# A change to a kernel

A Trainium2 kernel in Tile for eight cores. Each change is traced through the code before it is run; then its result is given, and at the end why.

## The reference

~~~python
import numpy as np
import jax
import jax.numpy as jnp
def _softmax(x, axis=-1):
    return jax.nn.softmax(x, axis=axis)
def _gelu(x):
    return jax.nn.gelu(x, approximate=True)
def _silu(x):
    return jax.nn.silu(x)
def _sigmoid(x):
    return jax.nn.sigmoid(x)
def _layernorm(x, axis=-1, eps=1e-05):
    m = jnp.mean(x, axis=axis, keepdims=True)
    v = jnp.var(x, axis=axis, keepdims=True)
    return (x - m) / jnp.sqrt(v + eps)
def _scatter_add(tgt, idx, src, axis=0):
    return tgt.at[idx].add(src)
def _segment_sum(src, seg, n):
    return jax.ops.segment_sum(src, seg, n)
kernel_name = 'mk_xattn_seq_d1_seqx_r4_28c815'
def setup_float32(seed: int=0):
    np.random.seed(seed)
    _w = jnp.asarray
    def _rec_inputs():
        import jax
        import jax.numpy as jnp
        _rk = jax.random.key(0)
        x = -0.0002928 + 1 * jax.random.normal(jax.random.fold_in(_rk, 1), (128, 128, 256), jnp.float32)
        _lenS = 128 - jax.random.randint(jax.random.fold_in(_rk, 7), (128,), 0, max(1, 128 // 4) + 1, jnp.int32)
        _lenS2 = 128 - jax.random.randint(jax.random.fold_in(_rk, 8), (128,), 0, max(1, 128 // 4) + 1, jnp.int32)
        _ctx_1024P = jax.random.normal(jax.random.fold_in(_rk, 11), (128, 16, 256), jnp.float32)
        _ctx_1024c = jax.random.dirichlet(jax.random.fold_in(_rk, 511), 0.3 * jnp.ones((16,), jnp.float32), (128, 128))
        _ctx_1024t = jnp.einsum('bsk,bkd->bsd', _ctx_1024c, _ctx_1024P)
        _ctx_1024t = _ctx_1024t * jax.lax.rsqrt(jnp.mean(jnp.square(_ctx_1024t)) + 1e-12) * 0.953939
        ctx_1024 = -1.39393e-06 + 0.999914 * (_ctx_1024t + 0.3 * jax.random.normal(jax.random.fold_in(_rk, 611), (128, 128, 256), jnp.float32))
        return (x, ctx_1024)
    x, ctx_1024 = _rec_inputs()
    def _L0_xattn_setup():
        import jax, jax.numpy as jnp
        import numpy as np
        D_MODEL = 256
        N_HEADS = 16
        D_K = D_MODEL // N_HEADS
        D_FF = 1024
        B, S = (2, 512)
        LN_EPS = 1e-05
        NEG_INF = -1e+30
        def layer_norm(x, g, b):
            mu = jnp.mean(x, axis=-1, keepdims=True)
            var = jnp.mean(jnp.square(x - mu), axis=-1, keepdims=True)
            return (x - mu) * jax.lax.rsqrt(var + LN_EPS) * g + b
        key = jax.random.key(0)
        ks = jax.random.split(key, 16)
        sd = 0.02
        inp = {'query': jax.random.normal(ks[0], (B, S, D_MODEL), jnp.float32), 'key': jax.random.normal(ks[1], (B, S, D_MODEL), jnp.float32), 'values': jax.random.normal(ks[2], (B, S, D_MODEL), jnp.float32), 'Wq': jax.random.normal(ks[3], (D_MODEL, D_MODEL), jnp.float32) * sd, 'bq': jnp.zeros((D_MODEL,), jnp.float32), 'Wk': jax.random.normal(ks[4], (D_MODEL, D_MODEL), jnp.float32) * sd, 'bk': jnp.zeros((D_MODEL,), jnp.float32), 'Wv': jax.random.normal(ks[5], (D_MODEL, D_MODEL), jnp.float32) * sd, 'bv': jnp.zeros((D_MODEL,), jnp.float32), 'Wo': jax.random.normal(ks[6], (D_MODEL, D_MODEL), jnp.float32) * sd, 'bo': jnp.zeros((D_MODEL,), jnp.float32), 'ln1_g': jnp.ones((D_MODEL,), jnp.float32), 'ln1_b': jnp.zeros((D_MODEL,), jnp.float32), 'W1': jax.random.normal(ks[7], (D_MODEL, D_FF), jnp.float32) * sd, 'b1': jnp.zeros((D_FF,), jnp.float32), 'W2': jax.random.normal(ks[8], (D_FF, D_MODEL), jnp.float32) * sd, 'b2': jnp.zeros((D_MODEL,), jnp.float32), 'ln2_g': jnp.ones((D_MODEL,), jnp.float32), 'ln2_b': jnp.zeros((D_MODEL,), jnp.float32), 'mask': 0}
        return inp
    _L0_xattn_all = _L0_xattn_setup()
    _L0_xattn_in = {k: v for k, v in _L0_xattn_all.items() if k in ('Wq', 'bq', 'Wk', 'bk', 'Wv', 'bv', 'Wo', 'bo', 'ln1_g', 'ln1_b', 'W1', 'b1', 'W2', 'b2', 'ln2_g', 'ln2_b')}
    del _L0_xattn_all
    return {'x': x, 'ctx_1024': ctx_1024, 'L0_xattn_Wq': _L0_xattn_in['Wq'], 'L0_xattn_bq': _L0_xattn_in['bq'], 'L0_xattn_Wk': _L0_xattn_in['Wk'], 'L0_xattn_bk': _L0_xattn_in['bk'], 'L0_xattn_Wv': _L0_xattn_in['Wv'], 'L0_xattn_bv': _L0_xattn_in['bv'], 'L0_xattn_Wo': _L0_xattn_in['Wo'], 'L0_xattn_bo': _L0_xattn_in['bo'], 'L0_xattn_ln1_g': _L0_xattn_in['ln1_g'], 'L0_xattn_ln1_b': _L0_xattn_in['ln1_b'], 'L0_xattn_W1': _L0_xattn_in['W1'], 'L0_xattn_b1': _L0_xattn_in['b1'], 'L0_xattn_W2': _L0_xattn_in['W2'], 'L0_xattn_b2': _L0_xattn_in['b2'], 'L0_xattn_ln2_g': _L0_xattn_in['ln2_g'], 'L0_xattn_ln2_b': _L0_xattn_in['ln2_b']}
def reference_float32(x, ctx_1024, L0_xattn_Wq, L0_xattn_bq, L0_xattn_Wk, L0_xattn_bk, L0_xattn_Wv, L0_xattn_bv, L0_xattn_Wo, L0_xattn_bo, L0_xattn_ln1_g, L0_xattn_ln1_b, L0_xattn_W1, L0_xattn_b1, L0_xattn_W2, L0_xattn_b2, L0_xattn_ln2_g, L0_xattn_ln2_b):
    import jax
    import jax.numpy as jnp
    def _L0_xattn_ref(query, key, values, Wq, bq, Wk, bk, Wv, bv, Wo, bo, ln1_g, ln1_b, W1, b1, W2, b2, ln2_g, ln2_b, mask):
        import jax, jax.numpy as jnp
        import numpy as np
        D_MODEL = 256
        N_HEADS = 16
        D_K = D_MODEL // N_HEADS
        D_FF = 1024
        B, S = (2, 512)
        LN_EPS = 1e-05
        NEG_INF = -1e+30
        def layer_norm(x, g, b):
            mu = jnp.mean(x, axis=-1, keepdims=True)
            var = jnp.mean(jnp.square(x - mu), axis=-1, keepdims=True)
            return (x - mu) * jax.lax.rsqrt(var + LN_EPS) * g + b
        b, s, d = query.shape
        q = (query @ Wq + bq).reshape(b, s, N_HEADS, D_K).transpose(0, 2, 1, 3)
        k = (key @ Wk + bk).reshape(b, s, N_HEADS, D_K).transpose(0, 2, 1, 3)
        v = (values @ Wv + bv).reshape(b, s, N_HEADS, D_K).transpose(0, 2, 1, 3)
        scores = jnp.einsum('bhqd,bhkd->bhqk', q, k) / jnp.sqrt(jnp.float32(D_K))
        i = jnp.arange(s)[:, None]
        j = jnp.arange(s)[None, :]
        allowed = j < i + mask
        scores = jnp.where(allowed, scores, NEG_INF)
        attn = jax.nn.softmax(scores, axis=-1)
        if mask == 0:
            attn = attn.at[:, :, 0, :].set(0.0)
        ctx = jnp.einsum('bhqk,bhkd->bhqd', attn, v)
        ctx = ctx.transpose(0, 2, 1, 3).reshape(b, s, d)
        attn_out = ctx @ Wo + bo
        x = layer_norm(query + attn_out, ln1_g, ln1_b)
        ffn = jax.nn.relu(x @ W1 + b1) @ W2 + b2
        out = layer_norm(x + ffn, ln2_g, ln2_b)
        return out
    x = _L0_xattn_ref(x, ctx_1024, ctx_1024, L0_xattn_Wq, L0_xattn_bq, L0_xattn_Wk, L0_xattn_bk, L0_xattn_Wv, L0_xattn_bv, L0_xattn_Wo, L0_xattn_bo, L0_xattn_ln1_g, L0_xattn_ln1_b, L0_xattn_W1, L0_xattn_b1, L0_xattn_W2, L0_xattn_b2, L0_xattn_ln2_g, L0_xattn_ln2_b, 0)
    return x
_drawn_inputs = setup_float32
def setup_float32(seed=0):
    import zlib
    import numpy as np
    out = dict(_drawn_inputs(seed))
    spreads = {'L0_xattn_bq': (0.0, 0.8),
     'L0_xattn_bk': (0.0, 0.8),
     'L0_xattn_bv': (0.0, 0.1),
     'L0_xattn_bo': (0.0, 0.1),
     'L0_xattn_ln1_g': (1.0, 0.2),
     'L0_xattn_ln1_b': (0.0, 0.1),
     'L0_xattn_b1': (0.0, 0.1),
     'L0_xattn_b2': (0.0, 0.1),
     'L0_xattn_ln2_g': (1.0, 0.2),
     'L0_xattn_ln2_b': (0.0, 0.1)}
    factors = {'L0_xattn_Wq': 8.0, 'L0_xattn_Wk': 8.0}
    for name, (base, spread) in spreads.items():
        noise = np.random.default_rng([zlib.crc32(name.encode()), seed]).standard_normal(out[name].shape)
        drawn = base * np.exp(spread * noise) if base else spread * noise
        out[name] = jnp.asarray(drawn.astype(out[name].dtype))
    for name, factor in factors.items():
        out[name] = (out[name] * factor).astype(out[name].dtype)
    return out
def setup_inputs():
    return {k: jnp.asarray(v).astype(jnp.bfloat16) for k, v in setup_float32(0).items()}
def reference(**inputs):
    out = reference_float32(**{k: v.astype(jnp.float32) for k, v in inputs.items()})
    return jax.tree.map(lambda v: v.astype(jnp.bfloat16), out)
~~~

## The kernel

This version passes the check below. Lines that stand in the diff are not repeated here, as marked.

~~~python
import numpy as np
import concourse.bass as bass
import concourse.tile as tile
from concourse import mybir
from concourse.libnrt import CoreAddress, get_dma_mask_from_physical, logical_to_physical_core_id
from concourse.masks import make_identity
F32 = mybir.dt.float32
BF = mybir.dt.bfloat16
I32 = mybir.dt.int32
ACT = mybir.ActivationFunctionType
OP = mybir.AluOpType
ET = mybir.EngineType
EPS = 1e-5
SHIFT = -12.0
P_ = "L0_xattn_"
NB = 16
GB = 4
NG = NB // GB
CHUNKS = [(0, 4), (4, 4), (8, 4), (12, 2), (14, 2)]
def input_shard_spec():
    ax = ("core_a", "core_b", "hbm")
    return {"x": (ax, None, None), "ctx_1024": (ax, None, None)}
def _peer(arm, rank):
    base = arm.logical - arm.logical % 8
    return CoreAddress.from_physical(logical_to_physical_core_id(base + rank, arm.node_id_4)), \
        logical_to_physical_core_id(base + rank, arm.node_id_4)
def kernel(tc, ins, outs):
    nc = tc.nc
    out = outs[0]
    x, c = ins["x"], ins["ctx_1024"]
    W = {k: ins[P_ + k] for k in ("Wq", "bq", "Wk", "bk", "Wv", "bv", "Wo", "bo", "ln1_g", "ln1_b",
                                  "W1", "b1", "W2", "b2", "ln2_g", "ln2_b")}
    from contextlib import ExitStack
    with ExitStack() as st:
        cons = st.enter_context(tc.sbuf_pool(name="cons", bufs=1))
# ... lines 36 to 42 stand in the diff
        wo = cons.tile([128, 2, 256], BF, name="wo")
        w1 = cons.tile([128, 2, 1024], BF, name="w1")
# ... lines 45 to 79 stand in the diff
        nc.gpsimd.iota(pidx[:], pattern=[[0, 1]], base=0, channel_multiplier=1)
        pbit = cons.tile([128, 1], I32, name="pbit")
        nc.vector.tensor_scalar(pbit[:], pidx[:], 16, None, OP.bitwise_and, OP.bypass)
        me = cons.tile([128, 1], F32, name="me")
# ... lines 84 to 114 stand in the diff
        for i, (s, n) in enumerate(CHUNKS):
            for b in range(s, s + n):
                chunk_of[b] = (i, b - s)
# ... lines 118 to 179 stand in the diff
                        for r2 in range(2):
                            rg = half * 2 + r2
                            kk = d["ke"] if par == 0 else d["ko"]
                            nc.tensor.matmul(s[:, rg, (t * 2 + par) * 128:(t * 2 + par + 1) * 128],
# ... lines 184 to 276 stand in the diff
                rank = arm.logical % 8
                tgt, tphys = _peer(arm, 0)
                if rank == 0:
                    if i == 0:
                        cc.wait_entry_barrier(synchronizes=[t[:] for t in recv])
                    total = 0
                    for r in range(1, 8):
                        _, ph = _peer(arm, r)
                        total += get_dma_mask_from_physical(ph, tphys).bit_count()
                    nc.sync.dma_start(out=out[s:s + n].rearrange("b s d -> s b d"), in_=ysend[i][:])
                    cc.wait_inc(cc.sems[i], total, acquire=[recv[i][:]])
                    for r in range(1, 8):
                        b0 = r * NB + s
                        nc.sync.dma_start(out=out[b0:b0 + n].rearrange("b s d -> s b d"),
                                          in_=recv[i][:, r - 1, :].rearrange("p (b d) -> p b d", b=n))
                else:
# ... lines 293 to 324 stand in the diff
~~~

## The check

Each version is built for the chip and then run in the instruction-level simulator with its race detector on. The run must end, and the outputs must be finite and agree with the reference within bounds. A version can fail by a data race, a semaphore race, a deadlock, NaN or inf, wrong values, a read of memory that it has not written, or a refusal by the build. The simulator fills memory that was never written with NaN and refuses most reads of bytes that still belong to an earlier tile. Tile gives a tile its slot at its first write; tiles of one tag take their slots in the order in which the code first writes them, while other ready work may be reordered; a deadlock over slots is found when the kernel is built.

## Change 1, to the kernel above

~~~diff
--- before.py
+++ after.py
@@ -36,7 +36,8 @@
         grp = st.enter_context(tc.sbuf_pool(name="grp", bufs=2))
         wk = st.enter_context(tc.sbuf_pool(name="wk", bufs=3))
         psS = st.enter_context(tc.psum_pool(name="psS", bufs=1))
-        ps = st.enter_context(tc.psum_pool(name="ps", bufs=4))
+        psY = st.enter_context(tc.psum_pool(name="psY", bufs=1))
+        ps = st.enter_context(tc.psum_pool(name="ps", bufs=3))
         wq = cons.tile([128, 2, 256], BF, name="wq")
         wkk = cons.tile([128, 2, 256], BF, name="wkk")
         wv = cons.tile([128, 2, 256], BF, name="wv")
@@ -45,35 +46,45 @@
         w2 = cons.tile([128, 8, 256], BF, name="w2")
         xs = [cons.tile([128, GB, 256], BF, name=f"xs{g}") for g in range(NG)]
         cs = [cons.tile([128, GB, 256], BF, name=f"cs{g}") for g in range(NG)]
-        prow = cons.tile([18, 128], BF, name="prow")
+        prow = cons.tile([14, 128], BF, name="prow")
         bvb = cons.tile([128, 256], BF, name="bvb")
         bob = cons.tile([128, 256], BF, name="bob")
         g2b = cons.tile([128, 256], BF, name="g2b")
         b2b = cons.tile([128, 256], BF, name="b2b")
-        b2l = cons.tile([1, 256], BF, name="b2l")
+        b2l = cons.tile([2, 256], BF, name="b2l")
+        def ldc(g):
+            nc.sync.dma_start(out=cs[g][:], in_=c[g * GB:(g + 1) * GB].rearrange("b s d -> s b d"))
         def ldx(g):
-            nc.sync.dma_start(out=cs[g][:], in_=c[g * GB:(g + 1) * GB].rearrange("b s d -> s b d"))
             nc.sync.dma_start(out=xs[g][:], in_=x[g * GB:(g + 1) * GB].rearrange("b s d -> s b d"))
+        def ldw(t, n):
+            nc.sync.dma_start(out=t[:], in_=W[n].rearrange("(t p) n -> p t n", p=128))
+        ldc(0)
+        ldw(wkk, "Wk")
         ldx(0)
-        for t, n in ((wkk, "Wk"), (wq, "Wq"), (wv, "Wv")):
-            nc.scalar.dma_start(out=t[:], in_=W[n].rearrange("(t p) n -> p t n", p=128))
+        ldw(wq, "Wq")
+        ldw(wv, "Wv")
         r = 0
         rows = {}
-        for n, k in (("bq", 2), ("bk", 2), ("ln1_g", 2), ("ln1_b", 2), ("b2", 2), ("b1", 8)):
-            nc.gpsimd.dma_start(out=prow[r:r + k, :], in_=W[n].rearrange("(t p) -> t p", p=128))
+        for n, k in (("bq", 2), ("ln1_g", 2), ("ln1_b", 2), ("b1", 8)):
+            nc.scalar.dma_start(out=prow[r:r + k, :], in_=W[n].rearrange("(t p) -> t p", p=128))
             rows[n] = r
             r += k
-        nc.gpsimd.dma_start(out=bvb[:], in_=W["bv"].rearrange("(o n) -> o n", o=1).broadcast_to([128, 256]))
-        nc.gpsimd.dma_start(out=bob[:], in_=W["bo"].rearrange("(o n) -> o n", o=1).broadcast_to([128, 256]))
-        nc.sync.dma_start(out=wo[:], in_=W["Wo"].rearrange("(t p) n -> p t n", p=128))
+        nc.scalar.dma_start(out=bvb[:], in_=W["bv"].rearrange("(o n) -> o n", o=1).broadcast_to([128, 256]))
+        ldw(wo, "Wo")
+        nc.sync.dma_start(out=bob[:], in_=W["bo"].rearrange("(o n) -> o n", o=1).broadcast_to([128, 256]))
+        ldc(1)
         ldx(1)
-        nc.sync.dma_start(out=w1[:], in_=W["W1"].rearrange("(t p) n -> p t n", p=128))
-        nc.sync.dma_start(out=w2[:], in_=W["W2"].rearrange("(t p) n -> p t n", p=128))
-        nc.gpsimd.dma_start(out=g2b[:], in_=W["ln2_g"].rearrange("(o n) -> o n", o=1).broadcast_to([128, 256]))
-        nc.gpsimd.dma_start(out=b2b[:], in_=W["ln2_b"].rearrange("(o n) -> o n", o=1).broadcast_to([128, 256]))
-        nc.gpsimd.dma_start(out=b2l[:], in_=W["b2"].rearrange("(o n) -> o n", o=1))
+        ldw(w1, "W1")
+        ldw(w2, "W2")
+        nc.sync.dma_start(out=b2l[0:1, :], in_=W["ln1_b"].rearrange("(o n) -> o n", o=1))
+        nc.sync.dma_start(out=b2l[1:2, :], in_=W["b2"].rearrange("(o n) -> o n", o=1))
+        nc.sync.dma_start(out=g2b[:], in_=W["ln2_g"].rearrange("(o n) -> o n", o=1).broadcast_to([128, 256]))
+        nc.sync.dma_start(out=b2b[:], in_=W["ln2_b"].rearrange("(o n) -> o n", o=1).broadcast_to([128, 256]))
+        ldc(2)
         ldx(2)
+        ldc(3)
         ldx(3)
+        nc.scalar.preload_act_table_set("natural_log_exp_and_others")
         ident = cons.tile([128, 128], BF, name="ident")
         make_identity(nc, ident[:])
         pidx = cons.tile([128, 1], I32, name="pidx")
@@ -84,31 +95,38 @@
         mo = cons.tile([128, 1], F32, name="mo")
         nc.vector.tensor_scalar(me[:], pbit[:], 0, None, OP.is_equal, OP.bypass)
         nc.vector.tensor_scalar(mo[:], pbit[:], 0, None, OP.not_equal, OP.bypass)
-        floor = cons.tile([128, 1], F32, name="floor")
-        nc.vector.tensor_scalar(floor[:], pidx[:], 0, 1e-37, OP.is_equal, OP.max)
-        ones1 = cons.tile([1, 128], BF, name="ones1")
-        nc.vector.memset(ones1[:], 1.0)
+        ones2 = cons.tile([2, 128], BF, name="ones2")
+        nc.vector.memset(ones2[:], 1.0)
+        epst = cons.tile([128, 1], F32, name="epst")
+        nc.vector.memset(epst[:], EPS)
         shift = cons.tile([128, 1], F32, name="shift")
         nc.vector.memset(shift[:], SHIFT)
-        epst = cons.tile([128, 1], F32, name="epst")
-        nc.vector.memset(epst[:], EPS)
-        nc.scalar.preload_act_table_set("natural_log_exp_and_others")
         vx = cons.tile([128, NB, 16, 17], BF, name="vx")
-        nc.gpsimd.memset(vx[:, :, :, 16:17], 1.0)
-        sums = cons.tile([128, NB, 16], F32, name="sums")
-        pcp = ps.tile([128, 32], BF, name="pcp", tag="mm")
-        nc.tensor.transpose(pcp[:, 0:18], prow[:], ident[0:18, 0:18])
-        pc = cons.tile([128, 18], F32, name="pc")
-        nc.vector.tensor_copy(pc[:], pcp[:, 0:18])
+        nc.vector.memset(vx[:, :, :, 16:17], 1.0)
+        rsum = cons.tile([128, NB, 16], F32, name="rsum")
+        pc = cons.tile([128, 14], F32, name="pc")
         bq = pc[:, rows["bq"]:rows["bq"] + 2]
-        bk = pc[:, rows["bk"]:rows["bk"] + 2]
         g1 = pc[:, rows["ln1_g"]:rows["ln1_g"] + 2]
-        bb1 = pc[:, rows["ln1_b"]:rows["ln1_b"] + 2]
-        fb1 = pc[:, rows["b1"]:rows["b1"] + 8]
-        bke = cons.tile([128, 2], F32, name="bke")
-        bko = cons.tile([128, 2], F32, name="bko")
-        nc.vector.tensor_scalar(bke[:], bk, me[:], None, OP.mult, OP.bypass)
-        nc.vector.tensor_scalar(bko[:], bk, mo[:], None, OP.mult, OP.bypass)
+        fb1r = pc[:, rows["b1"]:rows["b1"] + 8]
+        pcb = cons.tile([128, 14], BF, name="pcb")
+        fb1 = cons.tile([128, 8], F32, name="fb1")
+        dg = cons.tile([128, 2, 128], BF, name="dg")
+        def setup_params():
+            pcp = ps.tile([128, 32], BF, name="pcp", tag="mm")
+            nc.tensor.transpose(pcp[:, 0:14], prow[:], ident[0:14, 0:14])
+            nc.vector.tensor_copy(pc[:], pcp[:, 0:14])
+            nc.vector.tensor_copy(pcb[:], pcp[:, 0:14])
+        def setup_ffn():
+            p = ps.tile([128, 8], F32, name="pb1", tag="mm")
+            lb = rows["ln1_b"]
+            for f in range(8):
+                for k in range(2):
+                    nc.tensor.matmul(p[:, f:f + 1], w1[:, k, f * 128:(f + 1) * 128], pcb[:, lb + k:lb + k + 1],
+                                     start=k == 0, stop=k == 1)
+            nc.vector.tensor_tensor(fb1[:], p[:], fb1r, OP.add)
+            for k in range(2):
+                nc.vector.tensor_scalar(dg[:, k, :], ident[:], g1[:, k:k + 1], None, OP.mult, OP.bypass)
+                nc.vector.tensor_scalar(w1[:, k, :], w1[:, k, :], g1[:, k:k + 1], None, OP.mult, OP.bypass)
         recv = [cons.tile([128, 7, n * 256], BF, name=f"recv{i}") for i, (s, n) in enumerate(CHUNKS)]
         ysend = [cons.tile([128, n, 256], BF, name=f"ysend{i}") for i, (s, n) in enumerate(CHUNKS)]
         chunk_of = {}
@@ -118,62 +136,91 @@
         cc = st.enter_context(tc.collective(replica_groups=[list(range(8))],
                                             shared_outs=[t[:] for t in recv], sems=len(CHUNKS)))
         G = [dict() for _ in range(NG)]
-        def p_transpose(g):
-            d = G[g]
-            d["cT"] = grp.tile([128, 2, GB * 128], BF, name="cT", tag="cT")
-            d["xT"] = grp.tile([128, 2, GB * 128], BF, name="xT", tag="xT")
-            for src, dst, eng in ((cs[g], d["cT"], nc.vector), (xs[g], d["xT"], nc.vector)):
-                for h in range(2):
-                    tp = ps.tile([128, 2, 256], BF, name="tp", tag="mm")
-                    for j in range(2):
-                        for t in range(2):
-                            nc.tensor.transpose(tp[:, t, j * 128:(j + 1) * 128],
-                                                src[:, h * 2 + j, t * 128:(t + 1) * 128], ident[:])
-                    eng.tensor_copy(dst[:, :, h * 256:(h + 1) * 256], tp[:])
-        def p_k(g):
-            d = G[g]
-            d["ke"] = grp.tile([128, 2, GB * 128], BF, name="ke", tag="ke")
-            d["ko"] = grp.tile([128, 2, GB * 128], BF, name="ko", tag="ko")
-            for t in range(2):
-                p = ps.tile([128, 512], F32, name="pk", tag="mm")
+        A = {}
+        T = {"pe": 0.0, "act": 0.0, "dve": 0.0}
+        def pe(cyc):
+            T["pe"] += cyc / 1.95
+        def use(eng, ns):
+            T[eng] = max(T[eng], T["pe"]) + ns
+        def pick(act_ns, dve_ns):
+            a = max(T["act"], T["pe"]) + act_ns
+            d = max(T["dve"], T["pe"]) + dve_ns
+            e = "act" if a < d else "dve"
+            use(e, act_ns if e == "act" else dve_ns)
+            return e
+        def i_tp(g, which, h):
+            d = G[g]
+            src = cs[g] if which == "cT" else xs[g]
+            if h == 0:
+                d[which] = grp.tile([128, 2, GB * 128], BF, name=which, tag=which)
+            tp = ps.tile([128, 2, 256], BF, name="tp", tag="mm")
+            for j in range(2):
+                for t in range(2):
+                    nc.tensor.transpose(tp[:, t, j * 128:(j + 1) * 128],
+                                        src[:, h * 2 + j, t * 128:(t + 1) * 128], ident[:])
+            pe(512)
+            use("dve", 340)
+            nc.vector.tensor_copy(d[which][:, :, h * 256:(h + 1) * 256], tp[:])
+        def i_k(g, t):
+            d = G[g]
+            if t == 0:
+                d["ke"] = grp.tile([128, 2, GB * 128], BF, name="ke", tag="ke")
+                d["ko"] = grp.tile([128, 2, GB * 128], BF, name="ko", tag="ko")
+            p = ps.tile([128, 512], F32, name="pk", tag="mm")
+            for k in range(2):
+                nc.tensor.matmul(p[:], wkk[:, k, t * 128:(t + 1) * 128], d["cT"][:, k, :], start=k == 0, stop=k == 1)
+            pe(1024)
+            use("act", 580)
+            use("dve", 660)
+            nc.scalar.activation(d["ke"][:, t, :], p[:], ACT.Copy, scale=me[:])
+            nc.vector.tensor_scalar(d["ko"][:, t, :], p[:], mo[:], None, OP.mult, OP.bypass)
+        def i_q(g, t):
+            d = G[g]
+            if t == 0:
+                d["q"] = grp.tile([128, 2, GB * 128], BF, name="q", tag="q")
+            p = ps.tile([128, 512], F32, name="pq", tag="mm")
+            for k in range(2):
+                nc.tensor.matmul(p[:], wq[:, k, t * 128:(t + 1) * 128], d["xT"][:, k, :], start=k == 0, stop=k == 1)
+            pe(1024)
+            if pick(580, 660) == "act":
+                nc.scalar.activation(d["q"][:, t, :], p[:], ACT.Identity, bias=bq[:, t:t + 1])
+            else:
+                nc.vector.tensor_scalar(d["q"][:, t, :], p[:], bq[:, t:t + 1], None, OP.add, OP.bypass)
+        def i_v(g, h):
+            d = G[g]
+            p = ps.tile([128, 2, 16, 16], F32, name="pv", tag="mm")
+            for j in range(2):
+                b = h * 2 + j
                 for k in range(2):
-                    nc.tensor.matmul(p[:], wkk[:, k, t * 128:(t + 1) * 128], d["cT"][:, k, :],
-                                     start=k == 0, stop=k == 1)
-                nc.scalar.activation(d["ke"][:, t, :], p[:], ACT.Identity, bias=bke[:, t:t + 1], scale=me[:])
-                nc.vector.tensor_scalar(d["ko"][:, t, :], p[:], mo[:], bko[:, t:t + 1], OP.mult, OP.add)
-        def p_q(g):
-            d = G[g]
-            d["q"] = grp.tile([128, 2, GB * 128], BF, name="q", tag="q")
-            for t in range(2):
-                p = ps.tile([128, 512], F32, name="pq", tag="mm")
-                for k in range(2):
-                    nc.tensor.matmul(p[:], wq[:, k, t * 128:(t + 1) * 128], d["xT"][:, k, :],
-                                     start=k == 0, stop=k == 1)
-                nc.scalar.activation(d["q"][:, t, :], p[:], ACT.Identity, bias=bq[:, t:t + 1])
-        def p_v(g):
-            d = G[g]
-            for h in range(2):
-                p = ps.tile([128, 2, 16, 16], F32, name="pv", tag="mm")
-                for j in range(2):
-                    b = h * 2 + j
-                    for k in range(2):
-                        nc.tensor.matmul(p[:, j].rearrange("p h e -> p (h e)"), d["cT"][:, k, b * 128:(b + 1) * 128],
-                                         wv[:, k, :], start=k == 0, stop=k == 1)
-                b0 = g * GB + h * 2
-                nc.vector.tensor_tensor(vx[:, b0:b0 + 2, :, 0:16], p[:],
-                                        bvb[:].rearrange("p (o h e) -> p o h e", o=1, h=16).broadcast_to([128, 2, 16, 16]), OP.add)
-        def p_xb(g):
+                    nc.tensor.matmul(p[:, j].rearrange("p h e -> p (h e)"), d["cT"][:, k, b * 128:(b + 1) * 128],
+                                     wv[:, k, :], start=k == 0, stop=k == 1)
+            pe(1024)
+            use("dve", 600)
+            b0 = g * GB + h * 2
+            nc.vector.tensor_tensor(vx[:, b0:b0 + 2, :, 0:16], p[:],
+                                    bvb[:].rearrange("p (o h e) -> p o h e", o=1, h=16).broadcast_to([128, 2, 16, 16]),
+                                    OP.add)
+        def i_xb(g):
             d = G[g]
             d["xb"] = grp.tile([128, GB, 256], BF, name="xb", tag="xb")
             nc.gpsimd.tensor_tensor(d["xb"][:], xs[g][:],
                                     bob[:].rearrange("p (o n) -> p o n", o=1).broadcast_to([128, GB, 256]), OP.add)
-        A = {}
-        def a_scores(b):
+        def p_items(g):
+            it = []
+            for which in ("cT", "xT"):
+                for h in range(2):
+                    it.append((512, lambda which=which, h=h: i_tp(g, which, h)))
+            for fn in (i_k, i_q, i_v):
+                for t in range(2):
+                    it.append((1024, lambda fn=fn, t=t: fn(g, t)))
+            it.append((0, lambda: i_xb(g)))
+            return it
+        def e_scores(b):
             g, j = divmod(b, GB)
             d = G[g]
             s = psS.tile([128, 4, 512], F32, name="s", tag="s")
             e = wk.tile([128, 4, 512], BF, name="e", tag="e")
-            A[b] = e
+            A[b] = dict(e=e, s=s)
             for half in range(2):
                 for t in range(2):
                     for par in range(2):
@@ -184,93 +231,154 @@
                                              kk[rg * 32:(rg + 1) * 32, t, j * 128:(j + 1) * 128],
                                              d["q"][rg * 32:(rg + 1) * 32, t, j * 128:(j + 1) * 128],
                                              start=True, stop=True, tile_position=(rg * 32, 0))
-                eh = e[:, half * 2:half * 2 + 2, :]
-                nc.scalar.activation(eh, s[:, half * 2:half * 2 + 2, :], ACT.Exp, bias=shift[:], scale=0.25)
-                nc.gpsimd.affine_select(out=eh.rearrange("p a (h q) -> p (a h) q", q=128),
-                                        in_=eh.rearrange("p a (h q) -> p (a h) q", q=128),
-                                        pattern=[[0, 8], [1, 128]], compare_op=OP.is_ge, fill=0.0,
-                                        base=-1, channel_multiplier=-1)
-        def a_av(b):
-            g, j = divmod(b, GB)
-            e = A.pop(b)
+            pe(1200)
+        def e_exp(b, half):
+            e, s = A[b]["e"], A[b]["s"]
+            eh = e[:, half * 2:half * 2 + 2, :]
+            use("act", 1000)
+            nc.scalar.activation(eh, s[:, half * 2:half * 2 + 2, :], ACT.Exp, bias=shift[:], scale=0.25)
+            nc.gpsimd.affine_select(out=eh.rearrange("p a (h q) -> p (a h) q", q=128),
+                                    in_=eh.rearrange("p a (h q) -> p (a h) q", q=128),
+                                    pattern=[[0, 8], [1, 128]], compare_op=OP.is_ge, fill=0.0,
+                                    base=-1, channel_multiplier=-1)
+        def e_av(b):
+            a = A[b]
+            e = a["e"]
             o = ps.tile([128, 16, 17], F32, name="o", tag="mm")
-            for h in range(16):
+            order = [h for half in range(2) for h in range(16) if (h % 8) // 4 == half]
+            for h in order:
                 t, rem = divmod(h, 8)
                 rg, par = divmod(rem, 2)
                 col = (t * 2 + par) * 128
                 nc.tensor.matmul(o[:, h, :], e[:, rg, col:col + 128], vx[:, b, h, :], start=True, stop=True)
-            nc.vector.tensor_scalar(sums[:, b, :].rearrange("p (h o) -> p h o", o=1), o[:, :, 16:17], floor[:], None,
-                                    OP.max, OP.bypass)
-            rs = wk.tile([128, 16], F32, name="rs", tag="rs")
-            nc.vector.reciprocal(rs[:], sums[:, b, :])
+            pe(850)
+            use("dve", 510)
+            rs = rsum[:, b, :].rearrange("p (h o) -> p h o", o=1)
+            nc.vector.tensor_scalar(rs, o[:, :, 16:17], 1e-30, None, OP.max, OP.bypass)
             cx = wk.tile([128, 16, 16], BF, name="cx", tag="cx")
-            nc.vector.tensor_tensor(cx[:], o[:, :, 0:16],
-                                    rs[:].rearrange("p (h o) -> p h o", o=1).broadcast_to([128, 16, 16]), OP.mult)
+            rr = wk.tile([128, 16, 1], F32, name="rr", tag="rr")
+            nc.vector.reciprocal(rr[:], rs)
+            nc.vector.tensor_tensor(cx[:], o[:, :, 0:16], rr[:].broadcast_to([128, 16, 16]), OP.mult)
+            a["cx"] = cx
+        def e_ctxT(b):
+            a = A[b]
             ctp = ps.tile([128, 2, 128], BF, name="ctp", tag="mm")
-            cxf = cx[:].rearrange("p h e -> p (h e)")
+            cxf = a["cx"][:].rearrange("p h e -> p (h e)")
             for t in range(2):
                 nc.tensor.transpose(ctp[:, t, :], cxf[:, t * 128:(t + 1) * 128], ident[:])
+            pe(256)
             ct = wk.tile([128, 2, 128], BF, name="ct", tag="ct")
-            nc.scalar.copy(ct[:], ctp[:])
+            use("dve", 200)
+            nc.vector.tensor_copy(ct[:], ctp[:])
+            a["ct"] = ct
+        def e_wo(b):
+            g, j = divmod(b, GB)
+            a = A[b]
             zp = ps.tile([128, 256], F32, name="zp", tag="mm")
             for t in range(2):
-                nc.tensor.matmul(zp[:], ct[:, t, :], wo[:, t, :], start=t == 0, stop=t == 1)
+                nc.tensor.matmul(zp[:], a["ct"][:, t, :], wo[:, t, :], start=t == 0, stop=t == 1)
+            pe(512)
+            use("dve", 750)
             z = wk.tile([128, 256], F32, name="z", tag="z")
             nc.vector.tensor_tensor(z[:], zp[:], G[g]["xb"][:, j, :], OP.add)
-            mv, rstd = ln_stats(z[:], "1")
+            bs = wk.tile([128, 6], F32, name="bs", tag="bs")
+            nc.vector.bn_stats(bs[:], z[:])
+            mv = wk.tile([128, 2], F32, name="mv", tag="mv")
+            nc.vector.bn_aggr(mv[:], bs[:])
+            a["z"], a["mv"] = z, mv
+        def e_rstd(b):
+            a = A[b]
+            a["rstd"] = rstd_of(a["mv"][:, 1:2], 1, "1")
+        def rstd_of(var, n, tg):
+            use("act", 300)
+            lv = wk.tile([128, n], F32, name="lv" + tg, tag="lv" + tg)
+            rstd = wk.tile([128, n], F32, name="rstd" + tg, tag="rstd" + tg)
+            nc.scalar.activation(lv[:], var, ACT.Ln, bias=epst[:])
+            nc.scalar.activation(rstd[:], lv[:], ACT.Exp, scale=-0.5)
+            return rstd
+        def e_xh(b):
+            a = A[b]
+            use("dve", 325)
             xh = wk.tile([128, 256], BF, name="xh", tag="xh")
-            nc.vector.tensor_scalar(xh[:], z[:], mv[:, 0:1], rstd[:], OP.subtract, OP.mult)
+            nc.vector.tensor_scalar(xh[:], a["z"][:], a["mv"][:, 0:1], a["rstd"][:], OP.subtract, OP.mult)
+            a["xh"] = xh
+        def e_x1T(b):
+            g, j = divmod(b, GB)
+            a = A.pop(b)
             xtp = ps.tile([128, 2, 128], BF, name="xtp", tag="mm")
             for t in range(2):
-                nc.tensor.transpose(xtp[:, t, :], xh[:, t * 128:(t + 1) * 128], ident[:])
+                nc.tensor.transpose(xtp[:, t, :], a["xh"][:, t * 128:(t + 1) * 128], ident[:])
+            pe(256)
             if j == 0:
                 G[g]["x1T"] = grp.tile([128, 2, GB * 128], BF, name="x1T", tag="x1T")
-            for t in range(2):
-                nc.scalar.activation(G[g]["x1T"][:, t, j * 128:(j + 1) * 128], xtp[:, t, :], ACT.Identity,
-                                     bias=bb1[:, t:t + 1], scale=g1[:, t:t + 1])
-        def ln_stats(z, n):
-            bs = wk.tile([128, 6], F32, name="bs" + n, tag="bs" + n)
-            nc.vector.bn_stats(bs[:], z)
-            mv = wk.tile([128, 2], F32, name="mv" + n, tag="mv" + n)
-            nc.vector.bn_aggr(mv[:], bs[:])
-            rstd = wk.tile([128, 1], F32, name="rstd" + n, tag="rstd" + n)
-            lv = wk.tile([128, 1], F32, name="lv" + n, tag="lv" + n)
-            nc.scalar.activation(lv[:], mv[:, 1:2], ACT.Ln, bias=epst[:])
-            nc.scalar.activation(rstd[:], lv[:], ACT.Exp, scale=-0.5)
-            return mv, rstd
-        def f_1(g, f0, f1):
-            d = G[g]
-            if f0 == 0:
+            dst = G[g]["x1T"][:, :, j * 128:(j + 1) * 128]
+            if pick(270, 200) == "act":
+                nc.scalar.copy(dst, xtp[:])
+            else:
+                nc.vector.tensor_copy(dst, xtp[:])
+        def i_f1(g, f, c0, cn):
+            d = G[g]
+            if f == 0 and c0 == 0:
                 d["h"] = grp.tile([128, 8, GB * 128], BF, name="h", tag="h")
-            for f in range(f0, f1):
-                p = ps.tile([128, 512], F32, name="pf", tag="mm")
-                for k in range(2):
-                    nc.tensor.matmul(p[:], w1[:, k, f * 128:(f + 1) * 128], d["x1T"][:, k, :],
-                                     start=k == 0, stop=k == 1)
-                if f % 2 == 0:
-                    nc.scalar.activation(d["h"][:, f, :], p[:], ACT.Relu, bias=fb1[:, f:f + 1])
-                else:
-                    nc.vector.tensor_scalar(d["h"][:, f, :], p[:], fb1[:, f:f + 1], 0.0, OP.add, OP.max)
-        def f_2(b):
+            p = ps.tile([128, 512], F32, name="pf", tag="mm")
+            for k in range(2):
+                nc.tensor.matmul(p[:, 0:cn], w1[:, k, f * 128:(f + 1) * 128], d["x1T"][:, k, c0:c0 + cn],
+                                 start=k == 0, stop=k == 1)
+            pe(2 * cn)
+            ho = d["h"][:, f, c0:c0 + cn]
+            if pick(145 + cn / 1.2, 125 + cn / 0.96) == "act":
+                nc.scalar.activation(ho, p[:, 0:cn], ACT.Relu, bias=fb1[:, f:f + 1])
+            else:
+                nc.vector.tensor_scalar(ho, p[:, 0:cn], fb1[:, f:f + 1], 0.0, OP.add, OP.max)
+        Y = {}
+        def i_f2a(b):
             g, j = divmod(b, GB)
             d = G[g]
-            p = ps.tile([128, 256], F32, name="py", tag="mm")
-            nc.tensor.matmul(p[:], ones1[:], b2l[:], start=True, stop=False)
+            if b % 2 == 0:
+                Y[b // 2] = dict(p=psY.tile([128, 2, 256], F32, name="py", tag="py"))
+            p = Y[b // 2]["p"][:, b % 2, :]
+            nc.tensor.matmul(p, ones2[:], b2l[:], start=True, stop=False)
             for k in range(2):
-                nc.tensor.matmul(p[:, k * 128:(k + 1) * 128], d["x1T"][:, k, j * 128:(j + 1) * 128], ident[:],
+                nc.tensor.matmul(p[:, k * 128:(k + 1) * 128], d["x1T"][:, k, j * 128:(j + 1) * 128], dg[:, k, :],
                                  start=False, stop=False)
-            for f in range(8):
-                nc.tensor.matmul(p[:], d["h"][:, f, j * 128:(j + 1) * 128], w2[:, f, :],
-                                 start=False, stop=f == 7)
-            mv, rstd = ln_stats(p[:], "2")
-            nb = wk.tile([128, 1], F32, name="nb", tag="nb")
-            nc.vector.tensor_scalar(nb[:], mv[:, 0:1], rstd[:], -1.0, OP.mult, OP.mult)
-            yh = wk.tile([128, 256], BF, name="yh", tag="yh")
-            nc.scalar.activation(yh[:], p[:], ACT.Identity, bias=nb[:], scale=rstd[:])
-            yg = wk.tile([128, 256], BF, name="yg", tag="yg")
-            nc.gpsimd.tensor_tensor(yg[:], yh[:], g2b[:], OP.mult)
-            i, o = chunk_of[b]
-            nc.gpsimd.tensor_tensor(ysend[i][:, o, :], yg[:], b2b[:], OP.add)
+            for f in range(4):
+                nc.tensor.matmul(p, d["h"][:, f, j * 128:(j + 1) * 128], w2[:, f, :], start=False, stop=False)
+            pe(1536)
+        def i_f2b(b):
+            g, j = divmod(b, GB)
+            d = G[g]
+            p = Y[b // 2]["p"][:, b % 2, :]
+            for f in range(4, 8):
+                nc.tensor.matmul(p, d["h"][:, f, j * 128:(j + 1) * 128], w2[:, f, :], start=False, stop=f == 7)
+            pe(1024)
+            if b % 2 == 1:
+                y = Y[b // 2]
+                y["mv"] = wk.tile([128, 2, 2], F32, name="mvy", tag="mvy")
+                use("dve", 820)
+                for i in range(2):
+                    bs = wk.tile([128, 6], F32, name="bsy", tag="bsy")
+                    nc.vector.bn_stats(bs[:], y["p"][:, i, :])
+                    nc.vector.bn_aggr(y["mv"][:, i, :], bs[:])
+                defer(1, lambda: y_rstd(b // 2))
+        def y_rstd(pr):
+            y = Y[pr]
+            y["rstd"] = rstd_of(y["mv"][:, :, 1], 2, "y")
+            defer(1, lambda: y_out(pr))
+        def y_out(pr):
+            y = Y.pop(pr)
+            for i in range(2):
+                b = pr * 2 + i
+                use("dve", 450)
+                yh = wk.tile([128, 256], BF, name="yh", tag="yh")
+                nc.vector.tensor_scalar(yh[:], y["p"][:, i, :], y["mv"][:, i, 0:1], y["rstd"][:, i:i + 1],
+                                        OP.subtract, OP.mult)
+                yg = wk.tile([128, 256], BF, name="yg", tag="yg")
+                nc.gpsimd.tensor_tensor(yg[:], yh[:], g2b[:], OP.mult)
+                ci, o = chunk_of[b]
+                nc.gpsimd.tensor_tensor(ysend[ci][:, o, :], yg[:], b2b[:], OP.add)
+                if o == CHUNKS[ci][1] - 1:
+                    pending_send.append(ci)
+        pending_send = []
         def send(i):
             s, n = CHUNKS[i]
             for arm in tc.SwitchCoreId(engines=[ET.Pool, ET.SP], n=128):
@@ -293,32 +401,93 @@
                     mask = get_dma_mask_from_physical(arm.pa.phys, tphys)
                     cc.remote_dma(recv[i][:, rank - 1, :], ysend[i][:].rearrange("p b d -> p (b d)"),
                                   remote_sem=cc.sems[i], pid=tgt.pnc, routing_id=tgt.rid, dma_engine_mask=mask)
-        def proj(g):
-            p_transpose(g)
-            p_k(g)
-            p_q(g)
-            p_v(g)
-            p_xb(g)
-        proj(0)
-        a_scores(0)
-        for g in range(NG + 1):
+        deferred = []
+        now = [0]
+        def defer(n, fn):
+            deferred.append((now[0] + n, fn))
+        def tick():
+            now[0] += 1
+            due = [f for n, f in deferred if n <= now[0]]
+            deferred[:] = [(n, f) for n, f in deferred if n > now[0]]
+            for f in due:
+                f()
+        def ffn_items(g, halves=1):
+            it = []
+            n = GB * 128 // halves
+            for hf in range(halves):
+                for f in range(8):
+                    it.append((2 * n, lambda f=f, hf=hf: i_f1(g, f, hf * n, n)))
+                for j in range(hf * GB // halves, (hf + 1) * GB // halves):
+                    it.append((1536, lambda j=j: i_f2a(g * GB + j)))
+                    it.append((1024, lambda j=j: i_f2b(g * GB + j)))
+            return it
+        st.enter_context(tc.manual_schedule(engines={ET.PE, ET.Activation, ET.DVE, ET.Pool}))
+        setup_params()
+        for _, f in p_items(0):
+            f()
+        setup_ffn()
+        SEG = 5
+        for G0 in range(NG):
+            items = []
+            if G0 + 1 < NG:
+                items += p_items(G0 + 1)
+            if G0 >= 1:
+                items += ffn_items(G0 - 1)
+            total = sum(c_ for c_, _ in items)
+            done = [0]
+            nseg = [0]
+            first_ok = 0 if G0 + 1 < NG else SEG + 1
+            span = GB * SEG - first_ok
+            def fill(last=False):
+                nseg[0] += 1
+                goal = total * max(0, nseg[0] - first_ok) / span
+                while items and (done[0] + items[0][0] / 2 <= goal or last):
+                    c_, f = items.pop(0)
+                    done[0] += c_
+                    f()
+                tick()
+                while pending_send:
+                    send(pending_send.pop(0))
             for j in range(GB):
-                b = g * GB + j
-                if g < NG:
-                    a_av(b)
-                    if j + 1 < GB:
-                        a_scores(b + 1)
-                if g >= 1:
-                    if j == 0:
-                        f_1(g - 1, 0, 8)
-                    f_2(b - GB)
-                if g < NG - 1:
-                    (p_transpose, p_k, p_q, p_v)[j](g + 1)
-                    if j == 3:
-                        p_xb(g + 1)
-                if g < NG - 1 and j == GB - 1:
-                    a_scores(b + 1)
-            if g >= 1:
-                for i, (s, n) in enumerate(CHUNKS):
-                    if s // GB == g - 1:
-                        send(i)
+                k = G0 * GB + j
+                e_scores(k)
+                e_exp(k, 0)
+                fill()
+                e_exp(k, 1)
+                if k >= 2:
+                    e_x1T(k - 2)
+                fill()
+                if k >= 1:
+                    e_ctxT(k - 1)
+                fill()
+                if k >= 1:
+                    e_wo(k - 1)
+                fill()
+                if k >= 1:
+                    e_rstd(k - 1)
+                fill(last=j == GB - 1)
+                if k >= 1:
+                    e_xh(k - 1)
+                e_av(k)
+        items = ffn_items(NG - 1, 2)
+        def fill_n(n):
+            for _ in range(n):
+                if items:
+                    items.pop(0)[1]()
+            tick()
+            while pending_send:
+                send(pending_send.pop(0))
+        k = NB
+        e_x1T(k - 2)
+        fill_n(2)
+        e_ctxT(k - 1)
+        fill_n(2)
+        e_wo(k - 1)
+        fill_n(2)
+        e_rstd(k - 1)
+        fill_n(2)
+        e_xh(k - 1)
+        fill_n(2)
+        e_x1T(k - 1)
+        while items or deferred or pending_send:
+            fill_n(2)
~~~

### Trace

1. Hunks in order.
 - Pools: `psY` (bufs=1) is added and `ps` drops from 4 to 3.
 - Loads: `prow` and `b2l` are resized to [14,128] and [2,256], `bk` is dropped, and most loads move to sync or scalar.
 - Constants: `floor`, `bke`, `bko` and `bb1` go; `ones2`, `pcb`, `dg` and `fb1` come. `setup_ffn` scales `w1` in place.
 - Projection: split into items; the K bias is gone.
 - Attention: split into `e_*` steps, with `rsum` floored at 1e-30.
 - FFN: `py` holds a pair of batches in one bank; its norm is deferred through `defer`/`tick`.
 - Driver: `manual_schedule` on PE, Activation, DVE and Pool, a paced `fill`, and sends from `pending_send`.

2. PSUM space. `s` is [128,4,512] F32, four banks. `py` is 2·256·4 = 2048 bytes, one bank. `ps` has three banks, each tile at most 2048 bytes. 4+1+3 = 8, which is exactly the memory.

3. Parameters. Rows become bq 0, ln1_g 2, ln1_b 4, b1 6 to 13, 14 in all. `pcp[:, 0:14]` is transposed with `ident[0:14, 0:14]`, and `pc` and `pcb` are [128,14]. Both are written in `setup_params()`, called before any item. Both rows of `b2l` are loaded, and `ones2` has two rows. No removed name is read in the new text.

4. Algebra without bk. Does dropping it change the values? It adds q·bk to every key of one query, a constant under the softmax, so it cancels. Query row 0 has every entry zeroed by the select: sum 0, floored to 1e-30, reciprocal 1e30, times 0 gives 0, as the reference sets. For row 1 the sum is one term, exp(score − 12). Wq and Wk have spread 0.16, so q and k have spread near 2.6 and the score near 7. The floor needs a score below about −57, eight spreads out. Estimated from the product-sum tail, that is about 1e-8 per entry over 2048 entries, so it is not expected.

5. Algebra of LN1. `x1T` now holds the normalised value without gain or bias. `fb1` is b1 plus w1ᵀ·ln1_b, computed by the N=1 matmuls before the in-place `w1` multiply, in code order on the same tile, so Tile orders the read before the write. The residual uses `dg` = diag(g1), and `b2l` adds ln1_b and b2. The sum equals g1·xh + ln1_b + b2 + FFN. The extra rounding is one bf16 step on w1.

6. Accumulation bits. In `pb1` each column's pair finishes before the next `start`, so clearing the bank harms nothing. In `py` the order is f2a(0), f2b(0), f2a(1), f2b(1): the second `start=True` clears the bits of the first half only after its group is complete. The Trainium skill's PSUM page says `first_mm` clears bits, not data, so the first half survives for `bn_stats`.

7. Operand legality. `ACT.Copy` with `scale=me[:]` takes a [128,1] pointer; the ScalarE page lists scale as an immediate or a per-partition pointer. Every DVE instruction reading PSUM has just one PSUM tensor: `o` with `rr`, `zp` with `xb`, `p` with `fb1r` or `bvb`. Pool reads only SBUF. PE transposes write BF tiles from BF inputs.

8. Slot order of `mm`. With engines in code order, a tile is safe if its last reader is emitted before a later tile needs the slot. Each of `tp`, `pk`, `pq`, `pv`, `o`, `ctp`, `zp`, `xtp` and `pf` is read in the function that writes it. `s` is written in `e_scores(k)` and read by both `e_exp(k, …)` before `e_scores(k+1)`. No cycle here, with three slots or four.

9. Slot order of `py` is different: `y_out` reads it later. Can PE stall at the next pair's f2a while DVE needs PE before reaching `y_out`? In `i_f2b`, `defer(1, …)` falls due at the `tick()` ending the same fill; `y_out` falls due at the end of the next fill. The dangerous case is f2a of the next pair in the same fill as f2b of the odd batch.

10. Pacing for G0=1 and 2. Projection 4·512 + 6·1024 = 8192, FFN 8192 + 4·2560 = 18432, total 26624 over 20 fills: 1331.2 each. An item pops when its midpoint is reached. f2b of batch 1: midpoint 20992, ratio 15.77, fill 16. Next f2a: midpoint 22272, ratio 16.73, fill 17. f2b of batch 2: 23552, ratio 17.69, fill 18. So `y_rstd` is emitted at the end of fill 16, f2a in fill 17, and `y_out` right after it. PE work between the fills (`e_x1T`) precedes f2a. DVE reaches `y_out` without any PE instruction behind f2a, and ACT already has `y_rstd` ahead. PE waits, but no cycle exists under per-engine order.

11. Pacing for G0=3. Total 18432, `first_ok` 6, span 14: 1316.6 each. f2b odd: midpoint 12800, ratio 9.72, fill 16. f2a: 14080, ratio 10.69, fill 17. Same closing as step 10. The last f2b of each group pops in fill 20, and its `y_out` comes one fill later, long before the next f2a (fill 13 in G0=2, fill 14 or so in G0=3).

12. Does f1 run before its `x1T` exists? Group g−1's last transpose is `e_x1T(k-2)` at j=1, between fills 6 and 7. For G0=1 the first f1 midpoint is 8704, ratio 6.54, fill 7. For G0=3 `first_ok` 6 gives fill 7 too. Each lands just after the write, not before it.

13. Tail. `ffn_items(3, 2)`: the first half uses columns 0 to 255, batches 12 and 13, whose `e_x1T` ran at k=14 and 15. Four `fill_n(2)` take eight f1; the fifth takes f2a and f2b of 12, then `e_x1T(15)`, and the sixth takes 13. The second-half f1 follows `e_x1T(15)`. `y_out(5)` comes at the end of the first tail fill or earlier, before f2a(12). Eight f1 separate pair 6 from pair 7, so `y_out(6)` precedes f2a(14). The final loop drains deferred and pending sends.

14. Rotations. `grp` has two slots per tag. The third `q` is written in G0=1 after group 0's scores; the third `xb` in fill 7, after `e_wo(3)` at k=4; the third `x1T` at k=10, after group 0's FFN. The `wk` tags, three deep, live less than two batches. Closures bind `b`, `pr`, `f`, `j` and `hf` through parameters or defaults.

15. Sends. Pair 1 completes chunk 0, pairs 6 and 7 complete chunks 3 and 4; each is appended once, ascending. The `ysend` writes are emitted before `send`. The `wait_inc` on rank 0 waits for peers that need nothing later from rank 0. How `manual_schedule` treats the switch is not printed.

16. Weighing. No fault was found. The riskiest new access is PE's first write of the second `py`, emitted before DVE's `y_out` of the first. It closes through `defer(1, lambda: y_out(pr))` and the pacing, which place them in one fill with no PE-dependent DVE work between. What remains is the builder's handling of that order. The forecast is a pass.

Verdict before the run: it passes the check (chance of passing: 77 in 100).

### Result

The version passed the check.

## Why change 1 passed

A near version produced NaN or inf:

~~~text
concourse.bass_interp.WorkerFailure: Worker process crashed during simulation: 1 (exit code 1), 2 (exit code 1), 3 (exit code 1), 4 (exit code 1), 5 (exit code 1), 6 (exit code 1), 7 (exit code 1), 8 (exit code 1)
Worker 1 raised bass_rust.NonfiniteError: rsum_181 has 256 nonfinite elements, 0.78125%
(The other workers' errors are in this exception's `raised`, and on stderr.)
~~~

From that version to this one:

~~~diff
--- before.py
+++ after.py
@@ -88,7 +88,4 @@
         ident = cons.tile([128, 128], BF, name="ident")
         make_identity(nc, ident[:])
-        identz = cons.tile([128, 128], BF, name="identz")
-        nc.gpsimd.tensor_copy(identz[:], ident[:])
-        nc.gpsimd.memset(identz[0:1, 0:1], 0.0)
         pidx = cons.tile([128, 1], I32, name="pidx")
         nc.gpsimd.iota(pidx[:], pattern=[[0, 1]], base=0, channel_multiplier=1)
@@ -258,7 +255,9 @@
             use("dve", 510)
             rs = rsum[:, b, :].rearrange("p (h o) -> p h o", o=1)
-            nc.vector.reciprocal(rs, o[:, :, 16:17])
+            nc.vector.tensor_scalar(rs, o[:, :, 16:17], 1e-30, None, OP.max, OP.bypass)
             cx = wk.tile([128, 16, 16], BF, name="cx", tag="cx")
-            nc.vector.tensor_tensor(cx[:], o[:, :, 0:16], rs.broadcast_to([128, 16, 16]), OP.mult)
+            rr = wk.tile([128, 16, 1], F32, name="rr", tag="rr")
+            nc.vector.reciprocal(rr[:], rs)
+            nc.vector.tensor_tensor(cx[:], o[:, :, 0:16], rr[:].broadcast_to([128, 16, 16]), OP.mult)
             a["cx"] = cx
         def e_ctxT(b):
@@ -267,5 +266,5 @@
             cxf = a["cx"][:].rearrange("p h e -> p (h e)")
             for t in range(2):
-                nc.tensor.transpose(ctp[:, t, :], cxf[:, t * 128:(t + 1) * 128], identz[:])
+                nc.tensor.transpose(ctp[:, t, :], cxf[:, t * 128:(t + 1) * 128], ident[:])
             pe(256)
             ct = wk.tile([128, 2, 128], BF, name="ct", tag="ct")
~~~

The easiest place to break was the softmax sum of query row 0. `affine_select` fills every entry of that row with 0, so `o[:, :, 16:17]` is 0 on partition 0 for every batch and head. The kernel before the change guarded this with `floor` (1 on partition 0, 1e-37 elsewhere). This version keeps a guard: `nc.vector.tensor_scalar(rs, o[:, :, 16:17], 1e-30, None, OP.max, OP.bypass)`. `rsum` then holds 1e-30 there, `rr` about 1e30, finite in F32, and `cx` is 0 · 1e30 = 0, the row that the reference sets to zero.

The near version wrote `nc.vector.reciprocal(rs, o[:, :, 16:17])`, a reciprocal of zero straight into `rsum`. Its message fits exactly: the operand `rs.broadcast_to([128, 16, 16])` has 128 · 16 · 16 = 32768 elements, and 256 = 16 heads · 16 copies on one partition, 1/128 = 0.78125%. The message names the tensor; that the partition is 0 follows from the code.

The deciding rule comes from the code (a fully masked row sums to zero) and from the message (the simulator rejects nonfinite values).

The trace in hindsight. The forecast was right, and step 4 decided it: "sum 0, floored to 1e-30, reciprocal 1e30, times 0 gives 0".

Step 11 is one fill off at "fill 14 or so in G0=3": the first f2a has midpoint 8192 + 768 = 8960, and 8960 / 1316.6 = 6.81, so it pops in fill 6 + 7 = 13. `y_out` in fill 1 is still far ahead.

Step 15 is false at "The wait_inc on rank 0 waits": by default it executes nothing; rank 0's later accesses to `recv[i]` wait for the count. Its conclusion survives.

Step 15 also touched on left-out builder behaviour under `manual_schedule`; the pass settles that for the checker, as it does step 10's `py` order. It settles nothing about the chip.

To carry over. When a change rewrites a masked softmax's normalisation, find any row whose mask removes every key and check that its zero sum is floored before the reciprocal and that the floor's reciprocal stays finite in the tile's dtype.
